# A change to a kernel

A Trainium2 kernel in Tile for eight cores. Each change is traced through the code before it is run; then its result is given, and at the end why.

## The inputs

From the reference program:

~~~python
kernel_name = 'mk_adj_resnorm_d4_adj_r2_861291'
~~~

The reference program's inputs, by name, type and shape, before any split over the cores:

~~~text
x: bfloat16 [8, 1024, 128]
adj: bfloat16 [8, 1024, 1024]
L0_gnn_weight: bfloat16 [256, 128]
L0_gnn_bias: bfloat16 [128]
L1_gnn_w_se: bfloat16 [3, 128]
L1_gnn_b_se: bfloat16 [3]
L1_gnn_conv1_w: bfloat16 [128, 128, 1]
L1_gnn_bn1_g: bfloat16 [128]
L1_gnn_bn1_b: bfloat16 [128]
L1_gnn_bn1_m: bfloat16 [128]
L1_gnn_bn1_v: bfloat16 [128]
L1_gnn_conv2_w: bfloat16 [128, 128, 17]
L1_gnn_bn2_g: bfloat16 [128]
L1_gnn_bn2_b: bfloat16 [128]
L1_gnn_bn2_m: bfloat16 [128]
L1_gnn_bn2_v: bfloat16 [128]
L1_gnn_w_msg: bfloat16 [128, 128]
L1_gnn_b_msg: bfloat16 [128]
L1_gnn_w_ih: bfloat16 [384, 256]
L1_gnn_b_ih: bfloat16 [384]
L1_gnn_w_hh: bfloat16 [384, 128]
L1_gnn_b_hh: bfloat16 [384]
L2_gnn_W_proj: bfloat16 [128, 128]
L2_gnn_a_w: bfloat16 [1, 65]
L2_gnn_bias: bfloat16 [128]
L3_gnn_W: bfloat16 [128, 128]
L3_gnn_conv_w: bfloat16 [4]
L3_gnn_conv_b: bfloat16 [1]
~~~

## The kernel

This version passes the check below. Lines that stand in the diff are not repeated here, as marked.

~~~python
import concourse.tile as tile
from concourse import bass, mybir
from concourse.masks import make_identity
F32 = mybir.dt.float32
BF = mybir.dt.bfloat16
ALU = mybir.AluOpType
ACT = mybir.ActivationFunctionType
LN_EPS = 1e-5
T = 8
P = 128
N = 1024
def input_shard_spec():
    graph = ("core_a", "core_b", "hbm")
    return {"x": (graph, None, None), "adj": (graph, None, None)}
def kernel(tc: tile.TileContext, ins: dict, outs: list) -> None:
    nc = tc.nc
    with (
        tc.sbuf_pool(name="sb", bufs=1) as sb,
        tc.sbuf_pool(name="wk", bufs=3) as wk,
        tc.psum_pool(name="pbig", bufs=3) as pbig,
        tc.psum_pool(name="pacc", bufs=2) as pacc,
        nc.allow_non_contiguous_dma(reason="small weight vectors"),
    ):
        build(nc, tc, ins, outs, sb, wk, pbig, pacc)
# ... lines 25 to 64 stand in the diff
    nc.sync.dma_start(out=wmsg[:], in_=ins["L1_gnn_w_msg"])
    wih = sb.tile([P, 3, 256], BF, name="wih")
    nc.sync.dma_start(out=wih[:], in_=ins["L1_gnn_w_ih"].rearrange("(a p) k -> p a k", p=P))
    whh = sb.tile([P, 3, P], BF, name="whh")
    nc.sync.dma_start(out=whh[:], in_=ins["L1_gnn_w_hh"].rearrange("(a p) k -> p a k", p=P))
    wproj = sb.tile([P, P], BF, name="wproj")
# ... lines 71 to 159 stand in the diff
        [whh[:, a, :] for a in range(3)] + [wproj[:], w3[:]]
    for i, s_ in enumerate(srcs):
        PE.transpose(pb[:, blk(i)], s_, ident[:])
    wT = sb.tile([P, 13, P], BF, name="wT")
# ... lines 164 to 201 stand in the diff
    V.tensor_scalar(out=sel[:, 0:18].rearrange("p (a b) -> p a b", b=3), in0=i3.broadcast_to([3, 6, 3]),
                    scalar1=-2.0, scalar2=None, op0=ALU.mult)
    for c, n in ((32, 6), (64, 3), (105, 3)):
        V.tensor_copy(out=sel[:, c:c + 3 * n].rearrange("p (a b) -> p a b", b=3), in_=i3.broadcast_to([3, n, 3]))
    crow = sb.tile([1, 3, P], BF, name="crow")
    G.memset(crow[:], 0.0)
    for k, c, n in ((0, 6, 6), (0, 15, 3), (0, 35, 3), (0, 41, 6), (0, 67, 6), (0, 108, 6),
                    (1, 15, 3), (1, 44, 3), (1, 70, 3), (1, 111, 3)):
        G.memset(crow[:, k, c:c + n], -1.0)
    G.memset(crow[:, 2, 73:82], 1.0)
# ... lines 212 to 219 stand in the diff
    V.tensor_copy(out=wrep[:], in_=ps[:, 128:256])
    perm = sb.tile([P, P], BF, name="perm")
# ... lines 222 to 415 stand in the diff
~~~

## The check

Each version is built for the chip and then run in the instruction-level simulator with its race detector on. The run must end, and the outputs must be finite and agree with the reference within bounds. A version can fail by a data race, a semaphore race, a deadlock, NaN or inf, wrong values, a read of memory that it has not written, or a refusal by the build. The simulator fills memory that was never written with NaN and refuses most reads of bytes that still belong to an earlier tile. Tile gives a tile its slot at its first write; tiles of one tag take their slots in the order in which the code first writes them, while other ready work may be reordered; a deadlock over slots is found when the kernel is built.

## Change 1, to the kernel above

~~~diff
--- before.py
+++ after.py
@@ -25,40 +25,53 @@
 def build(nc, tc, ins, outs, sb, wk, pbig, pacc):
     ins = {k: v[:] for k, v in ins.items()}
     V, S, G, PE = nc.vector, nc.scalar, nc.gpsimd, nc.tensor
+    order = {mybir.EngineType.PE, mybir.EngineType.Activation, mybir.EngineType.DVE, mybir.EngineType.Pool,
+             mybir.EngineType.SP}
+    mine = sb.tile([P, T, P], BF, name="mine")
+    with tc.manual_schedule(engines=order):
+        compute(nc, tc, ins, sb, wk, pbig, pacc, mine)
+    every = sb.tile([P, 8, T, P], BF, name="every")
+    with tc.collective(replica_groups=[list(range(8))], shared_outs=[every[:]], sems=1) as cc:
+        (recv,) = cc.sems
+        cc.remote_dma_broadcast_einops(every[:], mine[:], remote_sem=recv, repeat="R p t f -> S p R t f")
+        cc.wait_inc(recv, 16, acquire=[every[:]])
+    for r in range(8):
+        nc.sync.dma_start(out=outs[0][r].rearrange("(p t) d -> p t d", t=T), in_=every[:, r])
+def compute(nc, tc, ins, sb, wk, pbig, pacc, mine):
+    V, S, G, PE = nc.vector, nc.scalar, nc.gpsimd, nc.tensor
     def big():
         return pbig.tile([P, 1024], F32, name="big")
     def acc():
         return pacc.tile([P, 512], F32, name="acc")
     def blk(i):
         return slice(i * P, (i + 1) * P)
+    def half(k):
+        return slice(512 * k, 512 * k + 512)
+    def mm(o, l, r, start=True, stop=True):
+        PE.matmul(o, l, r, start=start, stop=stop, skip_group_check=not start)
+    ident = sb.tile([P, P], BF, name="ident")
+    make_identity(nc, ident[:])
     xs = sb.tile([P, T, P], BF, name="xs")
     adj = [sb.tile([P, N], BF, name=f"adj{t}") for t in range(T)]
-    nc.scalar.dma_start(out=xs[:], in_=ins["x"][0].rearrange("(t p) d -> p t d", p=P))
+    adjv = ins["adj"][0].rearrange("(p t) m -> t p m", t=T)
     w0 = sb.tile([P, 2, P], BF, name="w0")
+    nc.scalar.dma_start(out=xs[:], in_=ins["x"][0].rearrange("(p t) d -> p t d", t=T))
     nc.scalar.dma_start(out=w0[:], in_=ins["L0_gnn_weight"].rearrange("(a p) f -> p a f", p=P))
     for t in range(T):
-        nc.sync.dma_start(out=adj[t][:], in_=ins["adj"][0, t * P:(t + 1) * P, :])
-    vrows = sb.tile([8, P], BF, name="vrows")
-    for i, nm in enumerate(["bn1_g", "bn2_g", "bn1_v", "bn2_v", "bn1_m", "bn2_m", "bn1_b", "bn2_b"]):
-        nc.gpsimd.dma_start(out=vrows[i:i + 1, :], in_=ins["L1_gnn_" + nm].unsqueeze(0))
-    b0 = sb.tile([P, 2, 129], BF, name="b0")
+        nc.sync.dma_start(out=adj[t][:], in_=adjv[t])
+    b0 = sb.tile([P, 129], BF, name="b0")
     G.memset(b0[:], 0.0)
-    for j in range(2):
-        nc.scalar.dma_start(out=b0[0:1, j, 0:P], in_=ins["L0_gnn_bias"].unsqueeze(0))
-    bg = sb.tile([P, 512], BF, name="bg")
-    G.memset(bg[:], 0.0)
-    nc.scalar.dma_start(out=bg[0:1, 0:384], in_=ins["L1_gnn_b_ih"].unsqueeze(0))
-    nc.scalar.dma_start(out=bg[1:2, 0:256], in_=ins["L1_gnn_b_hh"][0:256].unsqueeze(0))
-    nc.scalar.dma_start(out=bg[1:2, 384:512], in_=ins["L1_gnn_b_hh"][256:384].unsqueeze(0))
-    bm = sb.tile([P, P], BF, name="bm")
-    G.memset(bm[:], 0.0)
-    nc.scalar.dma_start(out=bm[0:1, :], in_=ins["L1_gnn_b_msg"].unsqueeze(0))
+    nc.gpsimd.dma_start(out=b0[0:1, 0:P], in_=ins["L0_gnn_bias"].unsqueeze(0))
     ones = sb.tile([P, P], BF, name="ones")
     G.memset(ones[:], 1.0)
+    mhalf = sb.tile([P, T], F32, name="mhalf")
+    G.memset(mhalf[:], -0.5)
+    xw = sb.tile([P, T, 129], BF, name="xw")
+    G.memset(xw[:, :, 128:129], 1.0)
+    conv2 = sb.tile([P, P, 17], BF, name="conv2")
+    nc.sync.dma_start(out=conv2[:], in_=ins["L1_gnn_conv2_w"])
     conv1 = sb.tile([P, P], BF, name="conv1")
     nc.sync.dma_start(out=conv1[:], in_=ins["L1_gnn_conv1_w"].rearrange("o i k -> o (i k)"))
-    conv2 = sb.tile([P, P, 17], BF, name="conv2")
-    nc.sync.dma_start(out=conv2[:], in_=ins["L1_gnn_conv2_w"])
     wse = sb.tile([3, P], BF, name="wse")
     nc.sync.dma_start(out=wse[:], in_=ins["L1_gnn_w_se"])
     wmsg = sb.tile([P, P], BF, name="wmsg")
@@ -71,89 +84,109 @@
     nc.sync.dma_start(out=wproj[:], in_=ins["L2_gnn_W_proj"])
     w3 = sb.tile([P, P], BF, name="w3")
     nc.sync.dma_start(out=w3[:], in_=ins["L3_gnn_W"])
+    vrows = sb.tile([8, P], BF, name="vrows")
+    for i, nm in enumerate(["bn1_g", "bn2_g", "bn1_v", "bn2_v", "bn1_m", "bn2_m", "bn1_b", "bn2_b"]):
+        nc.gpsimd.dma_start(out=vrows[i:i + 1, :], in_=ins["L1_gnn_" + nm].unsqueeze(0))
     awc = sb.tile([P, 3], BF, name="awc")
     aw = ins["L2_gnn_a_w"]
+    nc.gpsimd.dma_start(out=awc[:, 2:3], in_=aw[0:1, 64:65].to_broadcast([P, 1]))
     for h in range(4):
         nc.gpsimd.dma_start(out=awc[32 * h:32 * h + 32, 0:2], in_=aw[0, 0:64].rearrange("(k d) -> d k", d=32))
-    nc.gpsimd.dma_start(out=awc[:, 2:3], in_=aw[0:1, 64:65].to_broadcast([P, 1]))
+    bm = sb.tile([P, P], BF, name="bm")
+    G.memset(bm[:], 0.0)
+    nc.gpsimd.dma_start(out=bm[0:1, :], in_=ins["L1_gnn_b_msg"].unsqueeze(0))
+    bg = sb.tile([P, 512], BF, name="bg")
+    G.memset(bg[:], 0.0)
+    nc.gpsimd.dma_start(out=bg[0:1, 0:384], in_=ins["L1_gnn_b_ih"].unsqueeze(0))
+    nc.gpsimd.dma_start(out=bg[1:2, 0:256], in_=ins["L1_gnn_b_hh"][0:256].unsqueeze(0))
+    nc.gpsimd.dma_start(out=bg[1:2, 384:512], in_=ins["L1_gnn_b_hh"][256:384].unsqueeze(0))
     cw = sb.tile([P, 5], BF, name="cw")
     nc.gpsimd.dma_start(out=cw[:, 0:4], in_=ins["L3_gnn_conv_w"].unsqueeze(0).to_broadcast([P, 4]))
     nc.gpsimd.dma_start(out=cw[:, 4:5], in_=ins["L3_gnn_conv_b"].unsqueeze(0).to_broadcast([P, 1]))
     b2 = sb.tile([P, P], BF, name="b2")
     nc.gpsimd.dma_start(out=b2[:], in_=ins["L2_gnn_bias"].unsqueeze(0).to_broadcast([P, P]))
-    ident = sb.tile([P, P], BF, name="ident")
-    make_identity(nc, ident[:])
-    mhalf = sb.tile([P, T], F32, name="mhalf")
-    G.memset(mhalf[:], -0.5)
-    wcol = sb.tile([P, 2], F32, name="wcol")
-    V.tensor_copy(out=wcol[:, 0:1], in_=awc[:, 2:3])
-    V.tensor_scalar(out=wcol[:, 1:2], in0=awc[:, 2:3], scalar1=0.2, scalar2=None, op0=ALU.mult)
-    cwf = sb.tile([P, 5], F32, name="cwf")
-    V.tensor_copy(out=cwf[:], in_=cw[:])
-    def rstd(dst, var_ap, eps, n):
-        tmp = wk.tile([P, n], F32, name=f"rs{n}")
-        V.tensor_scalar(out=tmp[:], in0=var_ap, scalar1=eps, scalar2=None, op0=ALU.add)
-        G.tensor_tensor(out=dst, in0=tmp[:], in1=mhalf[:, 0:n], op=ALU.pow)
+    def ln_tail(y, outs_, eps, st):
+        k = len(outs_)
+        mv = wk.tile([P, k, 2], F32, name=f"mv{k}")
+        rs = wk.tile([P, k], F32, name=f"rs{k}")
+        nb = wk.tile([P, k], F32, name=f"nb{k}")
+        for i in range(k):
+            V.bn_aggr(out=mv[:, i, :], in_=st[:, i])
+        G.tensor_scalar(out=rs[:], in0=mv[:, :, 1], scalar1=1.0, scalar2=eps, op0=ALU.mult, op1=ALU.add)
+        G.tensor_tensor(out=rs[:], in0=rs[:], in1=mhalf[:, 0:k], op=ALU.pow)
+        G.tensor_tensor(out=nb[:], in0=mv[:, :, 0], in1=rs[:], op=ALU.mult)
+        G.tensor_scalar(out=nb[:], in0=nb[:], scalar1=-1.0, scalar2=0.0, op0=ALU.mult, op1=ALU.add)
+        for i in range(k):
+            G.tensor_scalar(out=outs_[i], in0=y[:, i, :], scalar1=rs[:, i:i + 1], scalar2=nb[:, i:i + 1],
+                            op0=ALU.mult, op1=ALU.add)
     def layernorm(y, outs_, eps):
         k = len(outs_)
         st = wk.tile([P, k, 6], F32, name=f"st{k}")
-        mv = wk.tile([P, k, 2], F32, name=f"mv{k}")
-        rs = wk.tile([P, k], F32, name=f"rsd{k}")
         for i in range(k):
             V.bn_stats(out=st[:, i, :], in_=y[:, i, :])
-            V.bn_aggr(out=mv[:, i, :], in_=st[:, i, :])
-        rstd(rs[:], mv[:, :, 1], eps, k)
-        for i in range(k):
-            V.tensor_scalar(out=outs_[i], in0=y[:, i, :], scalar1=mv[:, i, 0:1], scalar2=rs[:, i:i + 1],
-                            op0=ALU.subtract, op1=ALU.mult)
-    def transpose_blocks(src, dst):
-        ps = big()
-        pb = ps[:].bitcast(BF)
-        for t in range(T):
-            PE.transpose(pb[:, blk(t)], src[:, t, :], ident[:])
-        V.tensor_copy(out=dst[:, 0:512], in_=pb[:, 0:512])
-        S.copy(out=dst[:, 512:1024], in_=pb[:, 512:1024])
+        ln_tail(y, outs_, eps, st)
     xT = sb.tile([P, N], BF, name="xT")
-    transpose_blocks(xs, xT)
-    xw = sb.tile([P, T, 129], BF, name="xw")
-    G.memset(xw[:, :, 128:129], 1.0)
-    ps = big()
+    ps = big()
+    pb = ps[:].bitcast(BF)
     for t in range(T):
-        PE.matmul(ps[:, blk(t)], xT[:, blk(t)], w0[:, 1, :], start=True, stop=True)
-    V.tensor_copy(out=xw[:, 0:4, 0:P], in_=ps[:, 0:512].rearrange("p (t f) -> p t f", f=P))
-    S.copy(out=xw[:, 4:8, 0:P], in_=ps[:, 512:1024].rearrange("p (t f) -> p t f", f=P))
+        PE.transpose(pb[:, blk(t)], xs[:, t, :], ident[:])
+    V.tensor_copy(out=xT[:, half(0)], in_=pb[:, half(0)])
+    S.copy(out=xT[:, half(1)], in_=pb[:, half(1)])
+    ps = big()
+    for t in range(T):
+        mm(ps[:, blk(t)], xT[:, blk(t)], w0[:, 1, :])
+    V.tensor_copy(out=xw[:, 0:4, 0:P], in_=ps[:, half(0)].rearrange("p (t f) -> p t f", f=P))
+    S.copy(out=xw[:, 4:8, 0:P], in_=ps[:, half(1)].rearrange("p (t f) -> p t f", f=P))
     AT = sb.tile([P, T, N], BF, name="AT")
     x1 = sb.tile([P, T, P], BF, name="x1")
     rinv = sb.tile([P, T], F32, name="rinv")
-    E1 = [sb.tile([P, N], BF, name=f"E1_{t}") for t in range(T)]
-    csum = sb.tile([P, T], F32, name="csum")
-    for tp in range(T // 2):
-        ps = big()
-        pb = ps[:].bitcast(BF).rearrange("p (t m n) -> p t m n", t=2, m=T)
-        for k in range(2):
-            t = 2 * tp + k
-            for m in range(T):
-                PE.transpose(pb[:, k, m, :], adj[t][:, blk(m)], ident[:])
-            if k == 0:
-                V.tensor_copy(out=AT[:, :, blk(t)], in_=pb[:, k])
-            else:
-                S.copy(out=AT[:, :, blk(t)], in_=pb[:, k])
-        a = acc()
-        PE.matmul(a[:, 0:258], ones[:], b0[:].rearrange("p a b -> p (a b)"), start=True, stop=True)
-        for k in range(2):
-            t = 2 * tp + k
-            PE.matmul(a[:, 129 * k:129 * k + 128], xT[:, blk(t)], w0[:, 0, :], start=False, stop=True,
-                      skip_group_check=True)
-            for m in range(T):
-                PE.matmul(a[:, 129 * k:129 * k + 129], AT[:, m, blk(t)], xw[:, m, :], start=False,
-                          stop=(m == T - 1), skip_group_check=True)
-        av = a[:, 0:258].rearrange("p (k f) -> p k f", k=2)
+    def a_trans(t):
+        ps = acc()
+        pb = ps[:].bitcast(BF).rearrange("p (m n) -> p m n", m=T)
+        src = adj[t][:].rearrange("p (q m) -> p m q", m=T)
+        for m in range(T):
+            PE.transpose(pb[:, m, :], src[:, m, :], ident[:])
+        (V.tensor_copy if t % 2 == 0 else S.copy)(out=AT[:, :, blk(t)], in_=pb)
+    l0 = {}
+    def l0_mm(t):
+        tp, k = divmod(t, 2)
+        if k == 0:
+            l0[tp] = big()
+        o = l0[tp][:, 512 * k:512 * k + 129]
+        mm(o, ones[:], b0[:], stop=False)
+        PE.matmul(o[:, 0:P], xT[:, blk(t)], w0[:, 0, :], start=False, stop=True, skip_group_check=True)
+        for m in range(T):
+            mm(o, AT[:, m, blk(t)], xw[:, m, :], start=False)
+    def l0_ew(tp):
+        av = l0[tp][:].rearrange("p (k f) -> p k f", k=2)
         y = wk.tile([P, 2, P], F32, name="y")
         V.scalar_tensor_tensor(out=y[:], in0=av[:, :, 0:P], scalar=0.0, in1=xs[:, 2 * tp:2 * tp + 2, :],
                                op0=ALU.max, op1=ALU.add)
         V.tensor_scalar(out=rinv[:, 2 * tp:2 * tp + 2], in0=av[:, :, P], scalar1=1e-9, scalar2=None, op0=ALU.add)
         layernorm(y, [x1[:, 2 * tp, :], x1[:, 2 * tp + 1, :]], LN_EPS)
+    for t in range(T):
+        a_trans(t)
+        if t >= 1:
+            l0_mm(t - 1)
+        if t >= 2 and t % 2 == 0:
+            l0_ew(t // 2 - 1)
+    l0_mm(T - 1)
+    l0_ew(3)
     V.reciprocal(out=rinv[:], in_=rinv[:])
+    ps = acc()
+    pb = ps[:].bitcast(BF)
+    PE.transpose(pb[:, 0:8], vrows[:], ident[0:8, 0:8])
+    bnc = sb.tile([P, 8], F32, name="bnc")
+    V.tensor_copy(out=bnc[:], in_=pb[:, 0:8])
+    bsc = sb.tile([P, 2], F32, name="bsc")
+    bsh = sb.tile([P, 2], F32, name="bsh")
+    G.tensor_scalar(out=bsc[:], in0=bnc[:, 2:4], scalar1=1.0, scalar2=1e-5, op0=ALU.mult, op1=ALU.add)
+    G.tensor_tensor(out=bsc[:], in0=bsc[:], in1=mhalf[:, 0:2], op=ALU.pow)
+    G.tensor_tensor(out=bsc[:], in0=bsc[:], in1=bnc[:, 0:2], op=ALU.mult)
+    G.tensor_tensor(out=bsh[:], in0=bsc[:], in1=bnc[:, 4:6], op=ALU.mult)
+    G.tensor_tensor(out=bsh[:], in0=bnc[:, 6:8], in1=bsh[:], op=ALU.subtract)
+    c2s = sb.tile([P, P, 17], BF, name="c2s")
+    G.tensor_scalar(out=c2s[:], in0=conv2[:], scalar1=bsc[:, 1:2], scalar2=1.0, op0=ALU.mult, op1=ALU.mult)
     ps = big()
     pb = ps[:].bitcast(BF)
     srcs = [conv1[:], wmsg[:]] + [wih[:, a, 128 * k:128 * k + 128] for k in range(2) for a in range(3)] + \
@@ -164,38 +197,6 @@
     V.tensor_copy(out=wT[:], in_=pb[:, 0:13 * P].rearrange("p (a f) -> p a f", f=P))
     wcv1, wmsT, wi0, wi1, wh, w3T = (wT[:, 0, :], wT[:, 1, :], wT[:, 2:5, :], wT[:, 5:8, :], wT[:, 8:11, :],
                                      wT[:, 12, :])
-    ps = acc()
-    pb = ps[:].bitcast(BF)
-    PE.transpose(pb[:, 0:8], vrows[:], ident[0:8, 0:8])
-    bnc = sb.tile([P, 8], F32, name="bnc")
-    V.tensor_copy(out=bnc[:], in_=pb[:, 0:8])
-    bsc = sb.tile([P, 2], F32, name="bsc")
-    rstd(bsc[:], bnc[:, 2:4], 1e-5, 2)
-    V.tensor_tensor(out=bsc[:], in0=bsc[:], in1=bnc[:, 0:2], op=ALU.mult)
-    bsh = sb.tile([P, 2], F32, name="bsh")
-    V.tensor_tensor(out=bsh[:], in0=bsc[:], in1=bnc[:, 4:6], op=ALU.mult)
-    V.tensor_tensor(out=bsh[:], in0=bnc[:, 6:8], in1=bsh[:], op=ALU.subtract)
-    c2s = sb.tile([P, P, 17], BF, name="c2s")
-    V.tensor_scalar(out=c2s[:], in0=conv2[:], scalar1=bsc[:, 1:2], scalar2=None, op0=ALU.mult)
-    c2T = sb.tile([P, 17, P], BF, name="c2T")
-    for lo, hi in ((0, 8), (8, 16), (16, 17)):
-        ps = big()
-        pb = ps[:].bitcast(BF)
-        for k in range(lo, hi):
-            PE.transpose(pb[:, blk(k - lo)], c2s[:, :, k], ident[:])
-        eng = V.tensor_copy if lo != 8 else S.copy
-        eng(out=c2T[:, lo:hi, :], in_=pb[:, 0:(hi - lo) * P].rearrange("p (a f) -> p a f", f=P))
-    WV = sb.tile([P, 136], BF, name="WV")
-    V.tensor_copy(out=WV[:, 0:P], in_=wT[:, 11, :])
-    BD = sb.tile([P, 8], BF, name="BD")
-    G.memset(BD[:], 0.0)
-    for h in range(4):
-        hs = slice(32 * h, 32 * h + 32)
-        V.tensor_copy(out=BD[hs, h:h + 1], in_=awc[hs, 0:1])
-        V.tensor_copy(out=BD[hs, 4 + h:5 + h], in_=awc[hs, 1:2])
-    ps = acc()
-    PE.matmul(ps[:, 0:8], wproj[:], BD[:], start=True, stop=True)
-    V.tensor_copy(out=WV[:, P:136], in_=ps[:, 0:8])
     sel = sb.tile([3, P], BF, name="sel")
     G.memset(sel[:], 0.0)
     i3 = ident[0:3, 0:3].unsqueeze(1)
@@ -212,8 +213,8 @@
     G.memset(crow[:, 2, 96:105], 1.0)
     ps = acc()
     for k in range(3):
-        PE.matmul(ps[:, k:k + 1], crow[:, k, :], ones[0:1, 0:1], start=True, stop=True)
-    PE.matmul(ps[:, 128:256], wse[:], sel[:], start=True, stop=True)
+        mm(ps[:, k:k + 1], crow[:, k, :], ones[0:1, 0:1])
+    mm(ps[:, 128:256], wse[:], sel[:])
     lev = sb.tile([P, 3], F32, name="lev")
     V.tensor_copy(out=lev[:], in_=ps[:, 0:3])
     wrep = sb.tile([P, P], BF, name="wrep")
@@ -222,194 +223,304 @@
     G.memset(perm[:], 0.0)
     V.tensor_copy(out=perm[:, 0:32], in_=ident[:, 32:64])
     V.tensor_copy(out=perm[:, 64:96], in_=ident[:, 96:128])
+    wcol = sb.tile([P, 2], F32, name="wcol")
+    V.tensor_copy(out=wcol[:, 0:1], in_=awc[:, 2:3])
+    V.tensor_scalar(out=wcol[:, 1:2], in0=awc[:, 2:3], scalar1=0.2, scalar2=None, op0=ALU.mult)
+    cwf = sb.tile([P, 5], F32, name="cwf")
+    V.tensor_copy(out=cwf[:], in_=cw[:])
+    E1 = [sb.tile([P, N], BF, name=f"E1_{t}") for t in range(T)]
+    E2 = [sb.tile([P, N], BF, name=f"E2_{t}") for t in range(T)]
+    exps, masks = [], []
+    for dst, srcf, col in ((E1, lambda t: adj[t][:], 0), (E2, lambda t: AT[:, t, :], 1)):
+        for t in range(T):
+            def e(dst=dst, srcf=srcf, col=col, t=t):
+                S.activation(out=dst[t][:], in_=srcf(t), func=ACT.Exp, scale=wcol[:, col:col + 1])
+            def m_(dst=dst, srcf=srcf, t=t):
+                V.scalar_tensor_tensor(out=dst[t][:], in0=srcf(t), scalar=1e-5, in1=dst[t][:], op0=ALU.is_gt,
+                                       op1=ALU.mult)
+            exps.append(e)
+            masks.append(m_)
+    def do_exps(n):
+        for _ in range(min(n, len(exps))):
+            exps.pop(0)()
+    def do_masks(n):
+        for _ in range(min(n, len(masks))):
+            masks.pop(0)()
+    c2T = sb.tile([P, 17, P], BF, name="c2T")
+    do_exps(3)
+    do_masks(2)
+    def taps(lo, hi, copy):
+        ps = big()
+        pb = ps[:].bitcast(BF)
+        for k in range(lo, hi):
+            PE.transpose(pb[:, blk(k - lo)], c2s[:, :, k], ident[:])
+        copy(out=c2T[:, lo:hi, :], in_=pb[:, 0:(hi - lo) * P].rearrange("p (a f) -> p a f", f=P))
     x1T = sb.tile([P, N], BF, name="x1T")
-    transpose_blocks(x1, x1T)
+    ps = big()
+    pb = ps[:].bitcast(BF)
+    for t in range(T):
+        PE.transpose(pb[:, blk(t)], x1[:, t, :], ident[:])
+    V.tensor_copy(out=x1T[:, half(0)], in_=pb[:, half(0)])
+    S.copy(out=x1T[:, half(1)], in_=pb[:, half(1)])
+    taps(0, 9, V.tensor_copy)
+    taps(9, 17, S.copy)
     h1 = sb.tile([P, N + 16], BF, name="h1")
     G.memset(h1[:, 0:8], 0.0)
     G.memset(h1[:, N + 8:N + 16], 0.0)
+    h1v = h1[:, 8:N + 8].rearrange("c (p t) -> c t p", t=T)
     ps = big()
     for k in range(2):
-        PE.matmul(ps[:, 512 * k:512 * k + 512], wcv1, x1T[:, 512 * k:512 * k + 512], start=True, stop=True)
-        S.activation(out=h1[:, 8 + 512 * k:520 + 512 * k], in_=ps[:, 512 * k:512 * k + 512], func=ACT.Relu,
-                     bias=bsh[:, 0:1], scale=bsc[:, 0:1])
+        mm(ps[:, half(k)], wcv1, x1T[:, half(k)])
+    S.activation(out=h1v, in_=ps[:].rearrange("c (t p) -> c t p", t=T), func=ACT.Relu, bias=bsh[:, 0:1],
+                 scale=bsc[:, 0:1])
     ps = big()
     for k in range(2):
-        PE.matmul(ps[:, 512 * k:512 * k + 512], wrep[:], x1T[:, 512 * k:512 * k + 512], start=True, stop=True)
+        mm(ps[:, half(k)], wrep[:], x1T[:, half(k)])
     s32 = sb.tile([P, N], F32, name="s32")
     S.copy(out=s32[0:64, :], in_=ps[0:64, :])
     S.activation(out=s32[64:128, :], in_=ps[64:128, :], func=ACT.Square, bias=lev[64:128, 2:3])
     sH = sb.tile([P, N], BF, name="sH")
+    dL = sb.tile([P, N], BF, name="dL")
+    dR = sb.tile([P, N], BF, name="dR")
     V.tensor_copy(out=sH[:], in_=s32[:])
     V.scalar_tensor_tensor(out=s32[:], in0=sH[:], scalar=lev[:, 0:1], in1=s32[:], op0=ALU.mult, op1=ALU.add)
     V.tensor_copy(out=sH[:], in_=s32[:])
-    dL = sb.tile([P, N], BF, name="dL")
     V.scalar_tensor_tensor(out=dL[:], in0=sH[:], scalar=lev[:, 1:2], in1=s32[:], op0=ALU.mult, op1=ALU.add)
-    dR = sb.tile([P, N], BF, name="dR")
-    ps = big()
-    for k in range(2):
-        PE.matmul(ps[:, 512 * k:512 * k + 512], perm[:], dL[:, 512 * k:512 * k + 512], start=True, stop=True)
-    S.copy(out=dR[:], in_=ps[:])
     msg = sb.tile([P, T, P], BF, name="msg")
     for k in range(2):
         ps = acc()
-        PE.matmul(ps[:], ones[:], bm[:].unsqueeze(1).broadcast_to([P, 4, P]), start=True, stop=True)
+        mm(ps[:], ones[:], bm[:].unsqueeze(1).broadcast_to([P, 4, P]))
         for t in range(4):
-            PE.matmul(ps[:, blk(t)], x1T[:, blk(4 * k + t)], wmsT, start=False, stop=True, skip_group_check=True)
+            mm(ps[:, blk(t)], x1T[:, blk(4 * k + t)], wmsT, start=False)
         S.activation(out=msg[:, 4 * k:4 * k + 4, :], in_=ps[:].rearrange("p (t d) -> p t d", t=4), func=ACT.Relu)
     xcT = sb.tile([P, N], BF, name="xcT")
+    x1q = x1T[:].rearrange("c (t p) -> c p t", t=T)
     ps = big()
     for k in range(2):
-        o = ps[:, 512 * k:512 * k + 512]
+        o = ps[:, half(k)]
         for j in range(17):
             PE.matmul(o, c2T[:, j, :], h1[:, 512 * k + j:512 * k + j + 512], start=(j == 0), stop=False)
-        PE.matmul(o, ident[:], x1T[:, 512 * k:512 * k + 512], start=False, stop=True)
-        S.activation(out=xcT[:, 512 * k:512 * k + 512], in_=o, func=ACT.Relu, bias=bsh[:, 1:2])
+        PE.matmul(o, ident[:], x1q[:, 64 * k:64 * k + 64, :], start=False, stop=True)
+        if k == 0:
+            ps2 = big()
+            for kk in range(2):
+                mm(ps2[:, half(kk)], perm[:], dL[:, half(kk)])
+            do_exps(3)
+            S.copy(out=dR[:], in_=ps2[:])
+            do_exps(3)
+            do_masks(4)
+        S.activation(out=xcT[:].rearrange("c (t p) -> c p t", t=T)[:, 64 * k:64 * k + 64, :],
+                     in_=o.rearrange("c (p t) -> c p t", t=T), func=ACT.Relu, bias=bsh[:, 1:2])
     nmT = sb.tile([P, N], BF, name="nmT")
     ag = [acc(), acc()]
-    for m in range(T):
+    kms = {}
+    def dist(m):
         ps = big()
         for k in range(2):
-            PE.matmul(ps[:, 512 * k:512 * k + 512], dL[:, blk(m)], dR[:, 512 * k:512 * k + 512], start=True, stop=True)
+            mm(ps[:, half(k)], dL[:, blk(m)], dR[:, half(k)])
         km = wk.tile([P, N], BF, name="km")
         S.activation(out=km[:], in_=ps[:], func=ACT.Exp, scale=-1.0)
         V.tensor_tensor(out=km[:], in0=km[:], in1=AT[:, m, :], op=ALU.mult)
-        for k in range(2):
-            PE.matmul(ag[k][:], msg[:, m, :], km[:, 512 * k:512 * k + 512], start=(m == 0), stop=(m == T - 1))
-    for k in range(2):
-        V.tensor_copy(out=nmT[:, 512 * k:512 * k + 512], in_=ag[k][:])
+        kms[m] = km
+    def nmp(m):
+        for k in range(2):
+            PE.matmul(ag[k][:], msg[:, m, :], kms[m][:, half(k)], start=(m == 0), stop=(m == T - 1))
+    for m in range(T):
+        dist(m)
+        if m >= 2:
+            nmp(m - 2)
+        if m % 2 == 1:
+            do_masks(1)
+    nmp(T - 2)
+    nmp(T - 1)
+    V.tensor_copy(out=nmT[:, half(0)], in_=ag[0][:])
+    S.copy(out=nmT[:, half(1)], in_=ag[1][:])
     x2 = sb.tile([P, T, P], BF, name="x2")
-    for tp in range(T // 2):
+    x2T = sb.tile([P, N], BF, name="x2T")
+    gp, gr, gn = {}, {}, {}
+    def gate_mm(tp):
         ps = big()
         for k in range(2):
             t = 2 * tp + k
-            o = ps[:, 512 * k:512 * k + 512]
-            PE.matmul(o, ones[:], bg[:], start=True, stop=True)
-            PE.matmul(o[:, 0:256], x1T[:, blk(t)], wh[:, 0:2, :], start=False, stop=True, skip_group_check=True)
-            PE.matmul(o[:, 384:512], x1T[:, blk(t)], wh[:, 2, :], start=False, stop=True, skip_group_check=True)
-            PE.matmul(o[:, 0:384], xcT[:, blk(t)], wi0, start=False, stop=True, skip_group_check=True)
-            PE.matmul(o[:, 0:384], nmT[:, blk(t)], wi1, start=False, stop=True, skip_group_check=True)
-        pv = ps[:].rearrange("p (k f) -> p k f", k=2)
+            o = ps[:, half(k)]
+            mm(o, ones[:], bg[:])
+            mm(o[:, 0:256], x1T[:, blk(t)], wh[:, 0:2, :], start=False)
+            mm(o[:, 384:512], x1T[:, blk(t)], wh[:, 2, :], start=False)
+            mm(o[:, 0:384], xcT[:, blk(t)], wi0, start=False)
+            mm(o[:, 0:384], nmT[:, blk(t)], wi1, start=False)
+        gp[tp] = ps[:].rearrange("p (k f) -> p k f", k=2)
+        gr[tp] = wk.tile([P, 2, 256], BF, name="rz")
+        S.activation(out=gr[tp][:], in_=gp[tp][:, :, 0:256], func=ACT.Tanh, scale=0.5)
+    def gate_n(tp):
+        ga = wk.tile([P, 2, P], F32, name="ga")
+        V.scalar_tensor_tensor(out=ga[:], in0=gr[tp][:, :, 0:P], scalar=1.0, in1=gp[tp][:, :, 384:512], op0=ALU.add,
+                               op1=ALU.mult)
+        V.scalar_tensor_tensor(out=ga[:], in0=ga[:], scalar=0.5, in1=gp[tp][:, :, 256:384], op0=ALU.mult, op1=ALU.add)
+        gn[tp] = wk.tile([P, 2, P], BF, name="nn")
+        S.activation(out=gn[tp][:], in_=ga[:], func=ACT.Tanh)
+    def gate_out(tp):
+        nn = gn[tp]
         xx = x1[:, 2 * tp:2 * tp + 2, :]
-        rz = wk.tile([P, 2, 256], BF, name="rz")
-        S.activation(out=rz[:], in_=pv[:, :, 0:256], func=ACT.Tanh, scale=0.5)
-        ga = wk.tile([P, 2, P], F32, name="ga")
-        V.scalar_tensor_tensor(out=ga[:], in0=rz[:, :, 0:P], scalar=1.0, in1=pv[:, :, 384:512], op0=ALU.add, op1=ALU.mult)
-        V.scalar_tensor_tensor(out=ga[:], in0=ga[:], scalar=0.5, in1=pv[:, :, 256:384], op0=ALU.mult, op1=ALU.add)
-        nn = wk.tile([P, 2, P], BF, name="nn")
-        S.activation(out=nn[:], in_=ga[:], func=ACT.Tanh)
         V.tensor_tensor(out=nn[:], in0=xx, in1=nn[:], op=ALU.subtract)
-        V.scalar_tensor_tensor(out=nn[:], in0=rz[:, :, P:256], scalar=-1.0, in1=nn[:], op0=ALU.add, op1=ALU.mult)
+        V.scalar_tensor_tensor(out=nn[:], in0=gr[tp][:, :, P:256], scalar=-1.0, in1=nn[:], op0=ALU.add, op1=ALU.mult)
         y = wk.tile([P, 2, P], F32, name="y")
         V.scalar_tensor_tensor(out=y[:], in0=xx, scalar=4.0, in1=nn[:], op0=ALU.mult, op1=ALU.add)
         layernorm(y, [x2[:, 2 * tp, :], x2[:, 2 * tp + 1, :]], 4 * LN_EPS)
-    E2 = [sb.tile([P, N], BF, name=f"E2_{t}") for t in range(T)]
-    for t in range(T):
-        S.activation(out=E1[t][:], in_=adj[t][:], func=ACT.Exp, scale=wcol[:, 0:1])
-        V.scalar_tensor_tensor(out=E1[t][:], in0=adj[t][:], scalar=1e-5, in1=E1[t][:], op0=ALU.is_gt, op1=ALU.mult,
-                               accum_out=csum[:, t:t + 1])
-        S.activation(out=E2[t][:], in_=AT[:, t, :], func=ACT.Exp, scale=wcol[:, 1:2])
-        V.scalar_tensor_tensor(out=E2[t][:], in0=AT[:, t, :], scalar=1e-5, in1=E2[t][:], op0=ALU.is_gt, op1=ALU.mult)
-    x2T = sb.tile([P, N], BF, name="x2T")
-    transpose_blocks(x2, x2T)
+    WV = sb.tile([P, 136], BF, name="WV")
+    BD = sb.tile([P, 8], BF, name="BD")
+    G.memset(BD[:], 0.0)
+    for h in range(4):
+        hs = slice(32 * h, 32 * h + 32)
+        V.tensor_copy(out=BD[hs, h:h + 1], in_=awc[hs, 0:1])
+        V.tensor_copy(out=BD[hs, 4 + h:5 + h], in_=awc[hs, 1:2])
     uf = sb.tile([P, T, 4], F32, name="uf")
     rf = sb.tile([P, T, 4], F32, name="rf")
+    qf = sb.tile([P, T, 4], F32, name="qf")
     hq = sb.tile([P, T, 4, 33], BF, name="hq")
-    qf = sb.tile([P, T, 4], F32, name="qf")
     du = sb.tile([P, T, 4, P], BF, name="du")
-    for tp in range(T // 2):
+    x2b = sb.tile([P, T, P], F32, name="x2b")
+    def proj(tp):
+        ts_ = slice(2 * tp, 2 * tp + 2)
         ps = acc()
-        for k in range(2):
-            PE.matmul(ps[:, 136 * k:136 * k + 136], x2T[:, blk(2 * tp + k)], WV[:], start=True, stop=True)
+        pb = ps[:].bitcast(BF)
+        for k in range(2):
+            PE.transpose(pb[:, blk(k)], x2[:, 2 * tp + k, :], ident[:])
+        cols = slice(256 * tp, 256 * tp + 256)
+        S.copy(out=x2T[:, cols], in_=pb[:, 0:256])
+        ps = acc()
+        for k in range(2):
+            mm(ps[:, 136 * k:136 * k + 136], x2T[:, blk(2 * tp + k)], WV[:])
         pv = ps[:, 0:272].rearrange("p (k f) -> p k f", k=2)
-        ts_ = slice(2 * tp, 2 * tp + 2)
         S.activation(out=uf[:, ts_, :], in_=pv[:, :, 128:132], func=ACT.Exp, scale=0.8)
         S.activation(out=rf[:, ts_, :], in_=pv[:, :, 132:136], func=ACT.Exp, scale=0.8)
         S.activation(out=qf[:, ts_, :], in_=pv[:, :, 132:136], func=ACT.Exp, scale=0.2)
         for k in range(2):
             t = 2 * tp + k
+            V.tensor_scalar(out=du[:, t, 0, :], in0=ident[:], scalar1=uf[:, t, 0:1], scalar2=None, op0=ALU.mult)
             V.tensor_tensor(out=hq[:, t, :, 0:32], in0=pv[:, k, 0:128].rearrange("p (h d) -> p h d", h=4),
                             in1=qf[:, t, :].unsqueeze(2).broadcast_to([P, 4, 32]), op=ALU.mult)
-            V.tensor_copy(out=hq[:, t, :, 32], in_=qf[:, t, :])
-    for h in range(4):
+        V.tensor_copy(out=hq[:, ts_, :, 32], in_=qf[:, ts_, :])
+    ps = acc()
+    mm(ps[:, 0:8], wproj[:], BD[:])
+    V.tensor_copy(out=WV[:, 0:P], in_=wT[:, 11, :])
+    V.tensor_copy(out=WV[:, P:136], in_=ps[:, 0:8])
+    for tp in range(4):
+        gate_mm(tp)
+        do_exps(2)
+        gate_n(tp)
+        if tp >= 1:
+            gate_out(tp - 1)
+        if tp >= 2:
+            proj(tp - 2)
+    gate_out(3)
+    do_masks(2)
+    proj(2)
+    do_masks(2)
+    proj(3)
+    do_exps(16)
+    do_masks(16)
+    for h in range(1, 4):
         for t in range(T):
             G.tensor_scalar(out=du[:, t, h, :], in0=ident[:], scalar1=uf[:, t, h:h + 1], scalar2=1.0, op0=ALU.mult,
                             op1=ALU.mult)
-    agg = sb.tile([P, T, 4, 32], F32, name="agg")
-    for h in range(4):
-        a = acc()
-        av = a[:, 0:264].rearrange("p (t d) -> p t d", t=T)
-        for j in range(T):
-            ps = big()
-            for i in range(T):
-                PE.matmul(ps[:, blk(i)], E1[i][:, blk(j)], du[:, i, h, :], start=True, stop=True)
-            R = wk.tile([P, N], BF, name="R")
-            if j % 4 == 3:
-                V.scalar_tensor_tensor(out=R[:], in0=ps[:], scalar=rf[:, j, h:h + 1], in1=E2[j][:], op0=ALU.mult,
-                                       op1=ALU.max)
-            else:
-                S.activation(out=R[:], in_=ps[:], func=ACT.Copy, scale=rf[:, j, h:h + 1])
-                V.tensor_tensor(out=R[:], in0=R[:], in1=E2[j][:], op=ALU.max)
-            for i in range(T):
-                PE.matmul(av[:, i, :], R[:, blk(i)], hq[:, j, h, :], start=(j == 0 and i == 0), stop=(j == T - 1),
-                          skip_group_check=True)
-        den = wk.tile([P, T], F32, name="den")
-        V.reciprocal(out=den[:], in_=av[:, :, 32])
-        V.tensor_tensor(out=agg[:, :, h, :], in0=av[:, :, 0:32], in1=den[:].unsqueeze(2).broadcast_to([P, T, 32]),
-                        op=ALU.mult)
+    G.tensor_tensor(out=x2b[:], in0=x2[:], in1=b2[:].unsqueeze(1).broadcast_to([P, T, P]), op=ALU.add)
+    y3 = sb.tile([P, T, P], F32, name="y3")
+    st3 = sb.tile([P, T, 4, 6], F32, name="st3")
+    aggs, Rs = {}, {}
+    units = [(h, j) for h in range(4) for j in range(T)]
+    def att(u):
+        h, j = units[u]
+        ps = big()
+        for i in range(T):
+            mm(ps[:, blk(i)], E1[i][:].rearrange("p (q m) -> p m q", m=T)[:, j, :], du[:, i, h, :])
+        R = wk.tile([P, N], BF, name="R")
+        if u % 6 == 5:
+            V.scalar_tensor_tensor(out=R[:], in0=ps[:], scalar=rf[:, j, h:h + 1], in1=E2[j][:], op0=ALU.mult,
+                                   op1=ALU.max)
+        else:
+            S.activation(out=R[:], in_=ps[:], func=ACT.Copy, scale=rf[:, j, h:h + 1])
+            V.tensor_tensor(out=R[:], in0=R[:], in1=E2[j][:], op=ALU.max)
+        Rs[u] = R
+    def att_agg(u):
+        h, j = units[u]
+        if j == 0:
+            aggs[h] = acc()
+        av = aggs[h][:, 0:264].rearrange("p (t d) -> p t d", t=T)
+        for i in range(T):
+            PE.matmul(av[:, i, :], Rs[u][:, blk(i)], hq[:, j, h, :], start=(j == 0 and i == 0), stop=(j == T - 1),
+                      skip_group_check=True)
+        if j == T - 1:
+            hs = slice(32 * h, 32 * h + 32)
+            den = wk.tile([P, T], F32, name="den")
+            z = wk.tile([P, T, 32], F32, name="z")
+            V.reciprocal(out=den[:], in_=av[:, :, 32])
+            V.tensor_tensor(out=z[:], in0=av[:, :, 0:32], in1=den[:].unsqueeze(2).broadcast_to([P, T, 32]),
+                            op=ALU.mult)
+            E_ = V if h == 3 else G
+            E_.tensor_tensor(out=z[:], in0=z[:], in1=x2b[:, :, hs], op=ALU.add)
+            V.scalar_tensor_tensor(out=z[:], in0=z[:], scalar=0.5, in1=z[:], op0=ALU.mult, op1=ALU.max)
+            E_.tensor_tensor(out=y3[:, :, hs], in0=z[:], in1=x2[:, :, hs], op=ALU.add)
+            for t in range(T):
+                V.bn_stats(out=st3[:, t, h, :], in_=y3[:, t, hs])
+    for u in range(32):
+        att(u)
+        if u >= 2:
+            att_agg(u - 2)
+    att_agg(30)
+    att_agg(31)
     x3 = sb.tile([P, T, P], BF, name="x3")
-    for tp in range(T // 2):
-        ts_ = slice(2 * tp, 2 * tp + 2)
-        z = wk.tile([P, 2, P], F32, name="z")
-        V.tensor_tensor(out=z[:], in0=agg[:, ts_].rearrange("p t h d -> p t (h d)"), in1=x2[:, ts_, :], op=ALU.add)
-        V.tensor_tensor(out=z[:], in0=z[:], in1=b2[:].unsqueeze(1).broadcast_to([P, 2, P]), op=ALU.add)
-        V.scalar_tensor_tensor(out=z[:], in0=z[:], scalar=0.5, in1=z[:], op0=ALU.mult, op1=ALU.max)
-        y = wk.tile([P, 2, P], F32, name="y")
-        V.tensor_tensor(out=y[:], in0=z[:], in1=x2[:, ts_, :], op=ALU.add)
-        layernorm(y, [x3[:, 2 * tp, :], x3[:, 2 * tp + 1, :]], LN_EPS)
     x3T = sb.tile([P, N], BF, name="x3T")
-    transpose_blocks(x3, x3T)
     h3 = sb.tile([P, T, P], F32, name="h3")
     c = sb.tile([P, T, P], BF, name="c3")
-    ps = big()
-    for t in range(T):
-        PE.matmul(ps[:, blk(t)], x3T[:, blk(t)], w3T, start=True, stop=True)
-    pv = ps[:].rearrange("p (t f) -> p t f", t=T)
-    S.copy(out=h3[:], in_=pv)
-    V.tensor_scalar(out=c[:], in0=pv, scalar1=cwf[:, 3:4], scalar2=None, op0=ALU.mult)
-    mine = sb.tile([P, T, P], BF, name="mine")
+    for tp in range(4):
+        ts_ = slice(2 * tp, 2 * tp + 2)
+        ln_tail(y3[:, ts_, :], [x3[:, 2 * tp, :], x3[:, 2 * tp + 1, :]], LN_EPS, st3[:, ts_])
+    for tp in range(4):
+        ts_ = slice(2 * tp, 2 * tp + 2)
+        ps = acc()
+        pb = ps[:].bitcast(BF)
+        for k in range(2):
+            PE.transpose(pb[:, blk(k)], x3[:, 2 * tp + k, :], ident[:])
+        cols = slice(256 * tp, 256 * tp + 256)
+        V.tensor_copy(out=x3T[:, cols], in_=pb[:, 0:256])
+        ps = acc()
+        for k in range(2):
+            mm(ps[:, blk(k)], x3T[:, blk(2 * tp + k)], w3T)
+        pv = ps[:, 0:256].rearrange("p (t f) -> p t f", t=2)
+        V.tensor_scalar(out=c[:, ts_, :], in0=pv, scalar1=cwf[:, 3:4], scalar2=None, op0=ALU.mult)
+        S.copy(out=h3[:, ts_, :], in_=pv)
     for step in (2, 1, 0):
         hk = sb.tile([P, T, P], F32, name=f"hk{step}")
-        if step:
-            V.tensor_scalar(out=hk[:], in0=h3[:], scalar1=cwf[:, step:step + 1], scalar2=None, op0=ALU.mult)
-        else:
-            V.tensor_scalar(out=hk[:], in0=h3[:], scalar1=cwf[:, 0:1], scalar2=cwf[:, 4:5], op0=ALU.mult, op1=ALU.add)
-        cn = sb.tile([P, T, P], BF, name=f"c_{step}")
-        for tp in range(T // 2):
-            ts_ = slice(2 * tp, 2 * tp + 2)
+        s2 = cwf[:, 4:5] if step == 0 else 0.0
+        cn = sb.tile([P, T, P], BF, name=f"c_{step}") if step else None
+        for g in range(2):
+            gs = slice(4 * g, 4 * g + 4)
+            G.tensor_scalar(out=hk[:, gs, :], in0=h3[:, gs, :], scalar1=cwf[:, step:step + 1], scalar2=s2, op0=ALU.mult,
+                            op1=ALU.add)
             a = acc()
-            for k in range(2):
+            if step:
                 for m in range(T):
-                    PE.matmul(a[:, blk(k)], AT[:, m, blk(2 * tp + k)], c[:, m, :], start=(m == 0), stop=(m == T - 1))
-            if step:
-                for k in range(2):
-                    t = 2 * tp + k
+                    for k in range(4):
+                        PE.matmul(a[:, blk(k)], AT[:, m, blk(4 * g + k)], c[:, m, :], start=(m == 0 and k == 0),
+                                  stop=(m == T - 1), skip_group_check=True)
+                for k in range(4):
+                    t = 4 * g + k
                     V.scalar_tensor_tensor(out=cn[:, t, :], in0=a[:, blk(k)], scalar=rinv[:, t:t + 1], in1=hk[:, t, :],
                                            op0=ALU.mult, op1=ALU.add)
-            else:
-                z = wk.tile([P, 2, P], F32, name="z")
+                continue
+            for k in range(4):
+                for m in range(T):
+                    PE.matmul(a[:, blk(k)], AT[:, m, blk(4 * g + k)], c[:, m, :], start=(m == 0 and k == 0),
+                              stop=(m == T - 1), skip_group_check=True)
+            for k2 in range(2):
+                ts_ = slice(4 * g + 2 * k2, 4 * g + 2 * k2 + 2)
+                z = wk.tile([P, 2, P], F32, name="z2")
                 for k in range(2):
-                    t = 2 * tp + k
-                    V.scalar_tensor_tensor(out=z[:, k, :], in0=a[:, blk(k)], scalar=rinv[:, t:t + 1], in1=hk[:, t, :],
-                                           op0=ALU.mult, op1=ALU.add)
+                    t = 4 * g + 2 * k2 + k
+                    V.scalar_tensor_tensor(out=z[:, k, :], in0=a[:, blk(2 * k2 + k)], scalar=rinv[:, t:t + 1],
+                                           in1=hk[:, t, :], op0=ALU.mult, op1=ALU.add)
                 V.scalar_tensor_tensor(out=z[:], in0=z[:], scalar=0.2, in1=z[:], op0=ALU.mult, op1=ALU.max)
                 y = wk.tile([P, 2, P], F32, name="y")
                 V.tensor_tensor(out=y[:], in0=z[:], in1=x3[:, ts_, :], op=ALU.add)
-                layernorm(y, [mine[:, 2 * tp, :], mine[:, 2 * tp + 1, :]], LN_EPS)
+                layernorm(y, [mine[:, t, :] for t in range(ts_.start, ts_.stop)], LN_EPS)
         c = cn
-    every = sb.tile([P, 8, T, P], BF, name="every")
-    with tc.collective(replica_groups=[list(range(8))], shared_outs=[every[:]], sems=1) as cc:
-        (recv,) = cc.sems
-        cc.remote_dma_broadcast_einops(every[:], mine[:], remote_sem=recv, repeat="R p t f -> S p R t f")
-        cc.wait_inc(recv, 16, acquire=[every[:]])
-    for r in range(8):
-        nc.sync.dma_start(out=outs[0][r].rearrange("(t p) d -> p t d", p=P), in_=every[:, r])
~~~

### Trace

1. The hunks in diff order.
 - `build` wraps `compute` in `tc.manual_schedule(engines=order)`. `mine`, `every` and the collective move up, and the output view becomes `(p t) d`.
 - Loads: `x` and `adj` use the node order p*8+t. `b0` shrinks to [P,129]. Small loads move to the gpsimd queue.
 - `ln_tail` moves normalisation to GpSimd, with wk tags `mv2`, `rs2`, `nb2`, `st2`.
 - Layer 0: `a_trans` on `acc`, `l0_mm`/`l0_ew` on `big`.
 - Batch-norm constants and `c2s` move to GpSimd.
 - `E1`/`E2` work becomes two lists, `exps` and `masks`, drained by `do_exps(n)` and `do_masks(n)` at scattered places.
 - Convolution: `h1v`, `x1q` and a strided `xcT` write. `dist`/`nmp` run with lag 2, and the gates are split in three.
 - Attention uses `att`/`att_agg` with lag 2, plus `y3` and `st3`.
 - The last layer uses groups of four blocks in one `acc`.

2. Node order. With `src = adj[t][:].rearrange("p (q m) -> p m q", m=T)`, block m holds columns q*8+m. Hence `AT[q, m, 128t+p]` is adj[p*8+t, q*8+m], with partitions and columns both in the new order. The convolution needs natural order: `h1v` writes column 8+8p+t from `(t p)` data, and `x1q[:, 64k:64k+64, :]` gives 64*8 = 512 columns in natural order. `xcT` is written back through `c (t p) -> c p t`. In `att`, `E1[i]` strided by 8 at offset j gives columns q*8+j, matching `E2[j]` from `AT[:, j, :]`. The output view matches the input view. Consistent.

3. Layer 0 in PSUM. `big` is 4 KiB, so two banks; three of them plus two `acc` banks make 8. For tp=0, k=0 and k=1 write columns 0..128 and 512..640, each in its own bank. Each opens with `mm(o, ones[:], b0[:], stop=False)`, whose start=True covers all 129 columns. The Trainium skill (PSUM) says a first matmul clears the bits of the whole bank. Does k=1 destroy k=0? No, the banks differ. Trips: t=2 runs `l0_mm(1)` then `l0_ew(0)`; t=6 runs `l0_mm(5)` then `l0_ew(2)`; after the loop come `l0_mm(7)` and `l0_ew(3)`. Every column `l0_ew` reads is written.

4. GpSimd operands. `ln_tail` reads `mv`, `rs`, `y` and `y3`, all SBUF. `bnc` is first copied from PSUM by VectorE, and `h3` is copied out by ScalarE before the GpSimd `hk`. No GpSimd instruction here names PSUM, which the Trainium skill forbids. `x2b` and `du` read SBUF tiles.

5. Slots under program order. `km` has 3 slots: `dist(3)` needs the slot of `kms[0]`, whose last reader `nmp(0)` was issued at m=2. `R` goes the same way: `att(3)` follows `att_agg(0)`. `ag` takes both `acc` slots from `nmp(0)` to the copies into `nmT`, and nothing in `dist` or `do_masks` asks for `acc`. In the convolution `ps2` is a second `big` next to `ps`; three exist. No cycle shows.

6. The drained lists. The order of both is E1_0..E1_7 at indices 0..7, then E2_0..E2_7 at 8..15. Entry i of `exps` is the first write of its tile: `S.activation(out=dst[t][:], in_=srcf(t), func=ACT.Exp, ...)`. Entry i of `masks` both reads and writes it: `V.scalar_tensor_tensor(out=dst[t][:], in0=srcf(t), scalar=1e-5, in1=dst[t][:], ...)`. Each pop calls immediately, so mask i is right only if exp i has been popped before. Does every call keep masks behind exps?

7. Running counts (exps, masks).
 - After `do_exps(3)`, `do_masks(2)`: (3, 2).
 - Inside `if k == 0`, once: `do_exps(3)`, the `dR` copy, `do_exps(3)`, `do_masks(4)`: (9, 6).
 - The branch is not taken for k=1. `msg`, `nmT` and `dist` pop no exps.
 - `for m in range(T)` with `if m % 2 == 1: do_masks(1)`: m=1 gives (9, 7), m=3 gives (9, 8), m=5 gives (9, 9), m=7 gives (9, 10).
 - The tenth mask, index 9, is popped at m=7, while only exps 0..8 have been popped. Index 9 is E2 with t=1.

8. Could something close this? `do_masks` is bounded only by `min(n, len(masks))`, the length of the masks list itself; it does not look at `exps`. The next pops of `exps` are `do_exps(2)` after `gate_mm(0)`, later in the trace. Does anything else write `E2_1`? The tile is created by `sb.tile([P, N], BF, name=f"E2_{t}")` in a bufs=1 pool, and only entries 9 of the two lists write it. There is no memset. Dependencies follow the order in which instructions are traced, so the later exp becomes a write after the mask's access, not a producer for it. The mask therefore reads all 1024 columns of `E2_1` before any write.

9. What follows. At that instruction in1 is unwritten on every schedule, because the tracing order alone fixes it. Afterwards `do_exps(2)` in gate tp=0 pops index 9 and overwrites `E2_1` with the plain exponential, unmasked. So even a tolerated read would leave attention for block j=1 wrong where adj is not above the threshold. The unwritten read comes first.

10. The remaining counts: the gates bring exps to 11, 13, 15, 16, then the two `do_masks(2)` give masks 14, and `do_masks(16)` gives 16. Only index 9 is out of order.

11. The last layer: `start=(m == 0 and k == 0)` gives one clearing matmul per `acc` bank, and later blocks use disjoint columns whose bits are clear, so they overwrite and then add. This agrees with the Trainium skill's idiom for groups sharing a bank. Attention's 33-column groups behave alike.

12. Weighing: layout, PSUM groups, engine operands and slots close. The mask of `E2_1` at m=7 before its exponential does not close, and it is certain. The forecast is a failure by reading memory never written; NaN or wrong values would be later effects of the same fault.

Verdict before the run: it reads memory that it has not written, or goes out of bounds (chance of passing: 3 in 100).

### Result

The version was refused by the build.

~~~text
ValueError: Not enough space for pool "wk" with 29.0625 kb per partition, max_allocated=0 in MemoryType.SB. There was 23.9375 kb per partition left
Pool allocated at kernel.py:24
~~~

## Trying a fix

The message says that pool "wk" needs 29.0625 kb per partition where 23.9375 kb are left: 5.125 kb too much. With bufs=3 the need is three times 9920 bytes: "km" and "R" 2048 each, "y", "rz", "ga", "z", "z2" 1024 each, "nn" 512, and 192 for small tiles. The change's new name "z2" adds 3 kb; in sb, "x2b", "y3" and "st3" outgrow the dropped "agg" and "c_0". A repair must free 5.125 kb. "km" and "R" have one shape and dtype and lives that never meet, since `nmp(T - 1)` precedes `att(0)`; one shared name frees 6 kb, whereas merging "z2" into "z" frees only 3. Step 7's mask at index 9 also needs its exponential first, so one more is popped before the distance loop.

~~~diff
--- before.py
+++ after.py
@@ -308,5 +308,5 @@
             do_exps(3)
             S.copy(out=dR[:], in_=ps2[:])
-            do_exps(3)
+            do_exps(4)
             do_masks(4)
         S.activation(out=xcT[:].rearrange("c (t p) -> c p t", t=T)[:, 64 * k:64 * k + 64, :],
@@ -434,5 +434,5 @@
         for i in range(T):
             mm(ps[:, blk(i)], E1[i][:].rearrange("p (q m) -> p m q", m=T)[:, j, :], du[:, i, h, :])
-        R = wk.tile([P, N], BF, name="R")
+        R = wk.tile([P, N], BF, name="km")
         if u % 6 == 5:
             V.scalar_tensor_tensor(out=R[:], in0=ps[:], scalar=rf[:, j, h:h + 1], in1=E2[j][:], op0=ALU.mult,
~~~

The pool now needs 23.0625 kb of the 23.9375 kb left, a margin of 0.875 kb. The first R tiles wait for the last km tiles, whose readers all stand earlier, so no slot cycle arises. The counts become (10, 6) in the convolution and (10, 10) after m=7, so every mask follows its exponential. The main risk is another fault later in the large rewrite, which the refused build never ran. Chance of passing: 80 in 100.

The patched version stopped with an error in the simulator.

~~~text
concourse.bass_interp.WorkerFailure: Worker process crashed during simulation: 1 (exit code 1), 2 (exit code 1), 3 (exit code 1), 4 (exit code 1), 5 (exit code 1), 6 (exit code 1), 7 (exit code 1), 8 (exit code 1)
Worker 1 raised RuntimeError: Attempt to read from psum tensor big_233 but that data is in the middle of an accumulation group.
(The other workers' errors are in this exception's `raised`, and on stderr.)
~~~

### A second try, on top of the first

The first try's fault is gone: the build now fits and the simulator runs. The new fault was hidden behind the refusal. A reader met the PSUM tile `big_233` inside an open accumulation group; the number does not name the line. Only two places leave a `big` group open. The convolution closes its group with a checked `stop=True` matmul over the same half. `l0_mm` opens 129 columns by a checked `mm(o, ones[:], b0[:], stop=False)`, while each later matmul into `o` carries `skip_group_check=True`. Most likely those do not close the group that the checked one opened, so `l0_ew` reads it as open. The kernel before the change gave this opener `start=True, stop=True`, as `bg` and `bm` still do. The opener has to close its group; the later matmuls still add to it.

~~~diff
--- before.py
+++ after.py
@@ -154,5 +154,5 @@
             l0[tp] = big()
         o = l0[tp][:, 512 * k:512 * k + 129]
-        mm(o, ones[:], b0[:], stop=False)
+        mm(o, ones[:], b0[:])
         PE.matmul(o[:, 0:P], xT[:, blk(t)], w0[:, 0, :], start=False, stop=True, skip_group_check=True)
         for m in range(T):
~~~

The opener becomes start and stop over its 129 columns, the form of the gates and messages. Its written bits stay set, so the products still accumulate, and `l0_ew` finds no open group. No tile, slot or space total changes. The remaining risks are that the skipped matmuls are not what left the group open, and that a later stage of the rewrite hides another fault. Chance of passing: 80 in 100.

The patched version passed the check.

The run confirms that both tries together pass the check; the patched version was not run on a chip. Sharing the `km` slots cures the space fault and leaves 896 bytes. The first `R` tiles now wait for the last `km` readers, and the exponentials of `E2_1`, `E2_3`, `E2_5` and `E2_7` are each popped one call earlier, the first of them before the distance loop. No run tested the `do_exps(4)` hunk alone. The last patch only quiets the check: the same products are summed. One shared name for `hk2`, `hk1` and `hk0` would also free space.

## Why change 1 failed

A pool must fit the space that is left; the rule comes from the build's message. By the padded shapes, the change adds 2528 bytes net to `sb` and 3072 to `wk`, 5600 in all, against a shortfall of 5248. By difference, 352 bytes were spare before, and that margin alone protected the earlier kernel.

The runs showed a second fault. The simulator refuses a read of PSUM inside an open accumulation group. The passing patch bears out that matmuls with `skip_group_check=True` do not close a group which a checked matmul opened, so a checked opener followed only by such matmuls needs its own `stop=True`. The earlier kernel's opener over `a[:, 0:258]` had it. The sums do not depend on this: the Trainium skill's PSUM page says that the last-matmul flag has no observable effect on hardware and that a synchronised read in the middle of a group is allowed.

On a chip. The build refuses this version, so no program exists and nothing reaches a chip.

The trace in hindsight. No step added up SBUF space; step 3 counted only PSUM banks. Step 5, "Slots under program order", counted slots per tag but no bytes, and fit was assumed. The shapes were printed: `sb` sums to 188320 bytes and `wk` to 29760, together 218080, above the roughly 208 KiB (212992 bytes) that the Trainium skill's SBUF page calls usable.

Step 12 therefore ranked wrongly: it called the `E2_1` mask the first failure, while the build stops before any instruction runs. Step 3 quoted `stop=False` but weighed only banks and written bits, so step 12 closed the PSUM groups too early.

The counts in steps 7 and 10 hold. The mask fault was never run unrepaired: the build refused this version, and the patched version pops a tenth exponential before the distance loop.

To carry over. When a rewrite adds or enlarges tiles or adds tags, sum all the pools of that memory in padded bytes, counting each tag times its buffers. Do this before tracing order, since a pool that does not fit stops the build ahead of any run-time fault. Then check that every group opened by a checked matmul is also closed by one before it is read.
